# A change to a kernel

A Trainium2 kernel in raw Bass. Each change is traced through the code before it is run; then its result is given, and at the end why.

## The inputs

The reference program's inputs, by name, type and shape:

~~~text
L0_attn_hidden_states: float32 [16, 512, 128]
L0_attn_Wq: float32 [128, 128]
L0_attn_bq: float32 [128]
L0_attn_Wk: float32 [128, 128]
L0_attn_bk: float32 [128]
L0_attn_Wv: float32 [128, 128]
L0_attn_bv: float32 [128]
L0_attn_Wo: float32 [128, 128]
L0_attn_bo: float32 [128]
L0_attn_rel_bias: float32 [32, 16]
L0_ffn_W1: float32 [8, 128, 512]
L0_ffn_b1: float32 [8, 512]
L0_ffn_W2: float32 [8, 512, 128]
L0_ffn_b2: float32 [8, 128]
L0_ffn_Wg: float32 [128, 8]
L0_ffn_bg: float32 [8]
~~~

## The kernel

This version passes the check below. Parts that the changes do not touch are left out, as marked.

~~~python
from contextlib import ExitStack
import numpy as np
import concourse.bass as bass
from concourse import mybir
from concourse.alu_op_type import AluOpType as ALU
F32 = mybir.dt.float32
BF16 = mybir.dt.bfloat16
F16 = mybir.dt.float16
I32 = mybir.dt.int32
U32 = mybir.dt.uint32
ACT = mybir.ActivationFunctionType
AXX = mybir.AxisListType.X
P = 128
S = 512
D = 128
H = 16
HD = D // H
T = S // P
BUCKETS = 32
FAR = 59
HALF = 64
# ... lines 22 to 26 left out
UH = 8
# ... lines 28 to 35 left out
NEWTON = 3
LN_STEPS = 4 + 3 * NEWTON
E = 8
TOPK = 2
# ... lines 40 to 43 left out
ROW = D + 4
ID_COL, W_COL = D, D + 1
C_IDS = 0
# ... lines 47 to 50 left out
C_IOTA = C_PADID + TJ
DEEP = 4
class Seq:
    def __init__(self, i, p):
        self.i, self.p, self.b = i, p, 2 * i + p
    def next(self, k):
        return Seq(self.i + (self.p + k) // 2, (self.p + k) % 2)
    @property
    def known(self):
        return isinstance(self.b, int)
def layer(nc, ctx, nb, io, out):
    sb = lambda name, shape, dt: ctx.enter_context(nc.sbuf_tensor(name, shape, dt))
    pb = lambda name, shape, dt: ctx.enter_context(nc.psum_tensor(name, shape, dt))
    sem = lambda name: ctx.enter_context(nc.semaphore(name))
# ... lines 65 to 67 left out
    ntiles = TOPK * tokens // TILE + E - 1
    ntiles += -ntiles % DEEP
    numbers_w = C_IOTA + ntiles
    wq = sb("wq", [P, D], F32)
    wk = sb("wk", [P, D], F32)
    wv = sb("wv", [P, D], F32)
    wo = sb("wo", [P, D], F32)
# ... lines 75 to 81 stand in the diff
    rel = sb("rel", [BUCKETS, H], F32)
    stacks = sb("stacks", [P, 4, 2, UH, S], BF16)
    qst = [stacks[0:ROWS2, n, 0] for n in range(4)]
    kst = [stacks[0:ROWS2, n, 1] for n in range(4)]
    pt = [sb(f"pt{n}", [P, 4, T, S], F32) for n in range(2)]
    vp = [sb(f"vp{n}", [P, T, H, 32], F32) for n in range(2)]
    band2 = sb("band2", [P, H, BW], F16)
    band1 = sb("band1", [P, H, B1W], F16)
    xin = [sb(f"xin{n}", [P, T, D], F32) for n in range(2)]
    xres = sb("xres", [P, T, D], F32)
    x2 = sb("x2", [P, T, D], F32)
    xn = sb("xn", [P, T, D], F32)
# ... lines 94 to 100 left out
    ctxt = sb("ctxt", [P, S], F32)
    den = sb("den", [P, S // HD], F32)
    rden = sb("rden", [P, S // HD], F32)
    rdenb = sb("rdenb", [P, S], F32)
    stats, mv, ln_a, ln_y, ln_t = (
# ... lines 106 to 116 left out
    numbers = sb("numbers", [P, numbers_w], F32)
    order = sb("order", [P, 2, P], BF16)
    rows = sb("rows", [P, T, TOPK, ROW], F32)
# ... lines 120 to 131 left out
    token_base = sb("token_base", [P, 1], F32)
# ... lines 133 to 152 left out
    misc = pb("misc", [P, S], F32)
# ... lines 154 to 175 left out
    before = cut(0, 1024, ntiles * E).rearrange("p (n e) -> p n e", e=E)
# ... lines 177 to 194 left out
    b1rows = vp[0][0:NPARTS].rearrange("s t h c -> s (t h c)").bitcast(BF16)
# ... lines 196 to 198 left out
    yp = [pvp[:, 0:TJ * D].rearrange("p (j d) -> p j d", j=TJ), misc[:, 0:TJ * D].rearrange("p (j d) -> p j d", j=TJ)]
    bias_consts_in = sem("bias_consts_in")
    consts_in = sem("consts_in")
    ones_set = sem("ones_set")
# ... lines 203 to 207 left out
    bias_out = sem("bias_out")
    toep_in = sem("toep_in")
    bias_chain = sem("bias_chain")
    steps_set = sem("steps_set")
    steps_out = [sem(f"steps_out{n}") for n in range(2)]
    static_in = [sem(f"static_in{n}") for n in range(2)]
# ... lines 214 to 219 stand in the diff
    misc_full = sem("misc_full")
    misc_free = sem("misc_free")
    parts_chain = sem("parts_chain")
    qk_parts = sem("qk_parts")
    qk_out = [sem(f"qk_out{n}") for n in range(2)]
    stack_in = [sem(f"stack_in{n}") for n in range(4)]
# ... lines 226 to 233 left out
    pv_done = sem("pv_done")
# ... lines 235 to 239 left out
    norm_in = sem("norm_in")
    ctxt_set = sem("ctxt_set")
# ... lines 242 to 244 left out
    ln2_chain = sem("ln2_chain")
    rows_set = sem("rows_set")
# ... lines 247 to 251 left out
    dispatched = sem("dispatched")
# ... lines 253 to 258 left out
    base_set = sem("base_set")
# ... lines 260 to 274 left out
    y_out = sem("y_out")
    w1_in = [sem(f"w1_in{n}") for n in range(DEEP)]
    rows_doubled = sem("rows_doubled")
    dummy_out = sem("dummy_out")
    dispatch_started = sem("dispatch_started")
    stats_seen = sem("stats_seen")
# ... lines 281 to 289 stand in the diff
        jobs = list(SLOT)
        if b == 0:
            jobs = [j for j in jobs if j not in ("out", "rowst")]
        if b < 2:
            jobs = [j for j in jobs if j not in ("gate", "rank")]
        if b + 2 > LAST:
            jobs = [j for j in jobs if j not in ("xt", "q", "k")]
# ... lines 297 to 299 left out
    def misc_count(seq, job):
        if not seq.known:
            return len(PROLOGUE) + len(slot_jobs(0)) + len(slot_jobs(1)) + len(SLOT) * (seq.b - 2) + SLOT.index(job) + 1
        before = len(PROLOGUE) + sum(len(slot_jobs(b)) for b in range(min(seq.b, nb)))
        return before + (TAIL if seq.b > LAST else slot_jobs(seq.b)).index(job) + 1
    def out_count(seq):
        return misc_count(seq.next(1), "out")
    def head_no(seq, h):
        return H * seq.b + h
    def slots(emit, eng):
# ... lines 310 to 331 left out
    def at_least(eng, sem_, value, from_):
        if not isinstance(from_, int) or from_ >= 0:
            eng.wait_ge(sem_, value)
    by_tile = lambda ap: ap.rearrange("(j p) r -> p j r", p=P)
    def experts_loads(sp):
        sp.wait_ge(pv_done, 4 * T * nb)
        sp.dma_start(b2rows.rearrange("s (e f) -> s e f", e=E)[:, :, 0:D], b_scr[:, E * DFF:].rearrange("s (e d) -> s e d", e=E)).then_inc(brow_in, 16)
# ... lines 339 to 346 left out
        sp.wait_ge(dispatched, 16 * TOPK * T * nb)
# ... lines 348 to 415 left out
    def experts_functions(act):
        act.wait_ge(tables_set, 1)
        def copy_rows(n, k):
            act.wait_ge(xgt_full, n + 1)
            at_least(act, h_full, n - 1, n - 2)
            nc.scalar.copy(xgt[k % 2], xgtp[k % 2]).then_inc(xgt_set, 1)
# ... lines 422 to 438 left out
                    functions(n + 2, (k + 2) % DEEP)
        tile_loop(turn, act)
    def chain_on(eng, sem_, before):
        done = [0]
        def link(ins):
            done[0] += 1
# ... lines 445 to 450 stand in the diff
            eng.wait_ge(qk_out[k], 16 * seq.b).then_inc(split_started, 1)
        base = 6 * seq.b + 3 * k
        eng.tensor_copy(parts[:, 0, :], src[:]).then_inc(parts_chain, 1)
        eng.wait_ge(parts_chain, base + 1)
        eng.tensor_tensor(rest[:], src[:], parts[:, 0, :], ALU.subtract).then_inc(parts_chain, 1)
        eng.wait_ge(parts_chain, base + 2).then_inc(split_started, 1)
        eng.tensor_copy(parts[:, 1, :], rest[:]).then_inc(parts_chain, 1)
        eng.wait_ge(parts_chain, base + 3)
        eng.tensor_tensor(parts[:, 2, :], rest[:], parts[:, 1, :], ALU.subtract).then_inc(qk_parts, 1)
    def experts_vectors(dve):
        link = chain_on(dve, table_chain, 0)
        link(nc.vector.tensor_copy(tab_pad, counts[:])).then_inc(pads_set, 1)
        link(nc.vector.tensor_tensor(cnt, counts[:], numbers[:, C_BASE:C_BASE + E], ALU.subtract))
        link(nc.vector.tensor_scalar(cnt, cnt, 1.0 / TILE, None, ALU.mult))
        wide = (P, E, per_expert)
        link(nc.vector.tensor_tensor(few, numbers[:, C_IOTA:C_IOTA + per_expert].rearrange("p (o n) -> p o n", o=1).to_broadcast(wide),
                                     cnt.rearrange("p (e o) -> p e o", o=1).to_broadcast(wide), ALU.is_lt))
        link(nc.vector.tensor_reduce(tcount, few, AXX, ALU.add))
        link(nc.vector.memset(one8, 1.0))
        link(nc.vector.tensor_tensor_scan(tsum, one8, tcount, 0.0, ALU.mult, ALU.add))
# ... lines 471 to 487 left out
        nc.vector.tensor_tensor(tab_row, tab_r, tab_t, ALU.add).then_inc(tables_set, 1)
# ... lines 489 to 493 left out
        def activations(n, k):
            dve.wait_ge(functions_set, n + 1)
            nc.vector.scalar_tensor_tensor(tanh[k % 2], tanh[k % 2], tab_silu[:, bass.ds(n, 1)], hp[k % 2], ALU.add, ALU.mult).then_inc(silu_set, 1)
            dve.wait_ge(silu_set, n + 1)
            at_least(dve, y_full, n - 1, n - 2)
            nc.vector.scalar_tensor_tensor(acts[k % 2], tanh[k % 2], 0.5, gelu[k % 2], ALU.mult, ALU.add).then_inc(acts_set, 1)
        def weigh(n, k):
            dve.wait_ge(y_full, n + 1)
            at_least(dve, y_out, 32 * (n - 1), n - 2)
            for j in range(TJ):
                ins = nc.vector.tensor_scalar(yw[k % 2][:, j, :], yp[k % 2][:, j, :], wts[k][:, j:j + 1], None, ALU.mult)
            ins.then_inc(y_set, 1)
# ... lines 506 to 519 left out
    def experts_scatters(pool):
        pool.wait_ge(x2_out, 16 * nb)
        pool.wait_ge(dummy_out, 16)
        def turn(m):
            for k in range(DEEP):
# ... lines 525 to 527 left out
                for j in range(TJ):
                    pool.indirect_dma_start(out, bass.IndirectOffsetOnAxis(ids[k][:, j:j + 1], 0), yw[k % 2][:, j, :], None, compute_op=ALU.add).then_inc(y_out, 16)
# ... lines 530 to 532 left out
    def _(sp):
        for dst, src in ((rel[:], io["rel"]), (onehot, io["onehot"]), (stepmask, io["stepmask"])):
            sp.dma_start(dst, src).then_inc(bias_consts_in, 16)
        def load_x(seq):
            if not (seq.known and seq.b < 2):
                sp.wait_ge(xn_set, seq.b - 1)
            sp.dma_start(xin[seq.p][:], io["x"][bass.ds(seq.b, 1)].rearrange("o (t p) d -> p (o t) d", p=P)).then_inc(x_in[seq.p], 16)
# ... lines 540 to 544 left out
        def load_stack(seq, half):
            buf = 2 * seq.p + half
            if not (seq.known and seq.b < 2):
                sp.wait_ge(s2_full, 2 * (H * (seq.b - 2) + UH * (half + 1)))
            for k in range(2):
                sp.wait_ge(qk_out[k], 16 * (seq.b + 1))
            for i in range(NPARTS):
                for j in range(NPARTS):
                    r = HD * (NPARTS * i + j)
                    for dst, which, part in ((qst, 0, i), (kst, 1, j)):
                        src = qk_scr[seq.p][which, part].rearrange("(h d) s -> d h s", d=HD)
                        sp.dma_start(dst[buf][r:r + HD], src[:, UH * half:UH * half + UH, :]).then_inc(stack_in[buf], 16)
# ... lines 557 to 559 left out
        load_x(Seq(0, 0))
        load_x(Seq(0, 1))
        static_rows = io["kstatic"].rearrange("r (o s) -> r o s", o=1).to_broadcast((ROWS2 - STACK, UH, S))
        sp.wait_ge(dummy_set, 1)
        sp.dma_start(by_tile(out[tokens:]), padrows[:, :, 0:D]).then_inc(dummy_out, 16)
        for dst, src in ((ident[:], io["ident"]), (wq[:], io["wq"]), (wk[:], io["wk"]),
                         (bq[:], io["bq"].rearrange("(p o) -> p o", o=1)), (bk[:], io["bk"].rearrange("(p o) -> p o", o=1))):
# ... lines 567 to 573 stand in the diff
        sp.dma_start(toep1, bass.AP(bias_scr.tensor, FWD, [[1, P], [S, H], [1, B1W]])).then_inc(toep_in, 16)
        for lo in (0, HALF):
            sp.dma_start(toep2[lo:lo + HALF], bass.AP(bias_scr.tensor, 0, [[1, HALF], [S, H], [1, BW]])).then_inc(toep_in, 16)
        for half in range(2):
            sp.wait_ge(steps_set, half + 1)
            for buf in (half, half + 2):
                sp.dma_start(qst[buf][STACK:ROWS1], steprows).then_inc(steps_out[half], 16)
            if half == 0:
                sp.dma_start(kst[0][STACK:ROWS2], static_rows).then_inc(static_in[0], 16)
                store_parts(Seq(0, 0))
                load_stack(Seq(0, 0), 0)
        for buf in range(1, 4):
            sp.dma_start(kst[buf][STACK:ROWS2], static_rows).then_inc(static_in[1], 16)
        load_stack(Seq(0, 0), 1)
        for dst, src in ((wg[:], io["wg"]), (order[:], io["order"]), (wo[:], io["wo"]),
                         (bg[:], io["bg"].rearrange("(o e) -> o e", o=1).to_broadcast((P, E))),
                         (bo[:], io["bo"].rearrange("(o d) -> o d", o=1).to_broadcast((P, D)))):
            sp.dma_start(dst, src).then_inc(late_consts_in, 16)
        sp.wait_ge(pads_set, 1)
        sp.dma_start(by_tile(disp[E * region:]), padrows[:]).then_inc(padded, 16)
        sp.dma_start(b1col[:], io["b1"].rearrange("e (a f) -> (e a) f", a=P // E)).then_inc(bcol_in, 16)
        sp.dma_start(b2col[:], io["b2"].rearrange("e (a d) -> (e a) d", a=P // E)).then_inc(bcol_in, 16)
# ... lines 596 to 601 left out
        def slot(seq):
            prev, nxt, inp = seq.next(-1), seq.next(1), seq.next(2)
            first = seq.known and seq.b == 0
            last = seq.known and seq.b == LAST
            inputs = not (seq.known and seq.b + 2 > LAST)
            if inputs:
                load_x(inp)
            if not first:
                if not (seq.known and seq.b == 1):
                    sp.wait_ge(misc_free, out_count(seq.next(-2)))
                sp.dma_start(xres[:], io["x"][bass.ds(prev.b, 1)].rearrange("o (t p) d -> p (o t) d", p=P)).then_inc(xres_in, 16)
# ... lines 613 to 626 left out
        def finish_ctx(seq):
# ... lines 628 to 631 left out
            sp.dma_start(den[:], heads[:, HD, :].rearrange("h (j n) -> h j n", j=HD)).then_inc(den_in, 16)
            sp.dma_start(ctxt[:], heads[:, 0:HD, :]).then_inc(norm_in, 16)
# ... lines 634 to 636 left out
            sp.dma_start(rdenb[:], rden_scr[seq.p].rearrange("(h o j) n -> h o (j n)", j=HD, o=1).to_broadcast((H, HD, S))).then_inc(norm_in, 16)
        def store_x2(seq):
            sp.wait_ge(misc_free, out_count(seq))
            sp.dma_start(out[0:tokens].rearrange("(b t p) d -> b p t d", p=P, t=T)[bass.ds(seq.b, 1)].rearrange("o p t d -> p (o t) d"),
                         x2[:]).then_inc(x2_out, 16)
        def load_expert_weights():
            sp.wait_ge(s2_full, 2 * H * LAST)
            sp.wait_ge(bcol_out, 32)
            sp.wait_ge(pv_done, 4 * T * LAST)
            sp.dma_start(b1rows, b_scr[:, 0:E * DFF]).then_inc(brow_in, 16)
            sp.dma_start(w1.rearrange("d (e f) -> d e f", e=E), io["w1"].rearrange("e d f -> d e f")).then_inc(w_in, 16)
            sp.dma_start(w2.rearrange("f (e d) -> f e d", d=D), io["w2"].rearrange("e (t f) d -> f (e t) d", f=P)).then_inc(w_in, 16)
        slots(slot, sp)
        end = Seq(LAST // 2, LAST % 2)
        sp.wait_ge(misc_free, out_count(Seq((LAST - 1) // 2, (LAST - 1) % 2)))
        sp.dma_start(xres[:], io["x"][LAST:LAST + 1].rearrange("o (t p) d -> p (o t) d", p=P)).then_inc(xres_in, 16)
# ... lines 653 to 658 left out
    def _(pe):
        filled = [0]
        def open_misc(count):
            if not (isinstance(count, int) and count == 1):
                pe.wait_ge(misc_free, count - 1)
        def job_xt(seq, count):
            open_misc(count)
            pe.wait_ge(xn_set, seq.b + 1)
            for t in range(T):
                mm = nc.tensor.transpose(misc[:, P * t:P * t + P], xn[:, t, :], ident[:])
            mm.then_inc(misc_full, 1)
        def job_project(seq, count, w, xt_count):
            open_misc(count)
            pe.wait_ge(misc_free, xt_count)
            nc.tensor.matmul(misc[:], w[:], xnt[seq.p][:], start=True, stop=True).then_inc(misc_full, 1)
        def job_v(seq, count):
# ... lines 675 to 677 left out
            mm.then_inc(misc_full, 1)
        def job_m(seq, half, count):
            open_misc(count)
            pe.wait_ge(s1_free, 4 * (head_no(seq, UH * half) + UH))
            nc.tensor.transpose(misc[0:UH * T, 0:P], negm[half][:], ident[:]).then_inc(misc_full, 1)
        def job_out(seq, count):
            open_misc(count)
            pe.wait_ge(ctxt_set, seq.b + 1)
            for t in range(T):
                mm = nc.tensor.matmul(misc[:, D * t:D * t + D], ctxt[:, P * t:P * t + P], wo[:], start=True, stop=True)
            mm.then_inc(misc_full, 1)
        def job_rowst(seq, count):
            open_misc(count)
            pe.wait_ge(rows_set, seq.b + 1)
            for t in range(T):
                mm = nc.tensor.transpose(misc[:, P * t:P * t + P], rows[:, t, 0, 0:D], ident[:])
            mm.then_inc(misc_full, 1)
        def job_gate(seq, count):
# ... lines 696 to 698 left out
            mm.then_inc(misc_full, 1)
        def job_rank(seq, count):
            open_misc(count)
            pe.wait_ge(chosen_set, seq.b + 1)
            for t in range(T + 1):
                dst = misc[:, E * t:E * t + E]
# ... lines 705 to 708 left out
            mm.then_inc(misc_full, 1)
# ... lines 710 to 723 left out
        def exp_scores(seq, h, pair):
# ... lines 725 to 730 left out
            for j in range(2):
# ... lines 732 to 734 left out
                for g in range(2):
                    q0 = P * t + HALF * g
# ... lines 737 to 739 left out
        def weigh_values(seq, h):
# ... lines 741 to 749 left out
            mm.then_inc(pv_done, 1)
        pe.wait_ge(bias_consts_in, 48)
        nc.tensor.matmul(s2p[0][0:H, 0, :], rel[:], onehot, start=True, stop=True).then_inc(bias_ps, 1)
        nc.tensor.matmul(s2p[1][0:STEPS, 0, 0:H], onehot[:, 0:1].to_broadcast((BUCKETS, STEPS)), rel[:], start=True, stop=True).then_inc(bias_ps, 1)
        pe.wait_ge(proj_in, 5 * 16)
        for n in range(2):
            s = Seq(0, n)
            k = PROLOGUE.index(f"xt{n}") + 1
# ... lines 758 to 762 left out
                job_v(s, k + 3)
        pe.wait_ge(static_in[0], 16)
        pe.wait_ge(steps_out[0], 32)
        pe.wait_ge(band1_set, 1)
        for h in range(UH):
            max_scores(Seq(0, 0), h, range(T))
# ... lines 769 to 774 stand in the diff
            max_scores(Seq(0, 0), h, range(T))
        def slot(seq):
            prev, nxt, inp = seq.next(-1), seq.next(1), seq.next(2)
            first = seq.known and seq.b == 0
            last = seq.known and seq.b == LAST
            inputs = not (seq.known and seq.b + 2 > LAST)
            for h in range(H):
# ... lines 782 to 785 left out
                if h == 0 and not (seq.known and seq.b < 2):
                    job_gate(seq.next(-2), misc_count(seq, "gate"))
                if h == 2 and not (seq.known and seq.b < 2):
                    job_rank(seq.next(-2), misc_count(seq, "rank"))
                if h == 4:
                    job_m(seq, 1, misc_count(seq, "m_mid"))
                if h == 6 and not last:
                    job_v(nxt, misc_count(seq, "v"))
                if inputs:
# ... lines 795 to 815 left out
        end = Seq(LAST // 2, LAST % 2)
        for h in range(4):
            weigh_values(end, h + 12)
        job_gate(end.next(-1), misc_count(end.next(1), "gate_a"))
        job_rank(end.next(-1), misc_count(end.next(1), "rank_a"))
        job_out(end, out_count(end))
        job_rowst(end, misc_count(end.next(1), "rowst"))
        job_gate(end, misc_count(end.next(1), "gate_b"))
        job_rank(end, misc_count(end.next(1), "rank_b"))
        experts_products(pe)
    @block.scalar
    def _(act):
        def copy_xt(seq, count):
            act.wait_ge(misc_full, count)
            nc.scalar.copy(xnt[seq.p][:], misc[:]).then_inc(misc_free, 1)
        def copy_q(seq, count):
            act.wait_ge(misc_full, count)
            if not (seq.known and seq.b == 0):
                act.wait_ge(qk_parts, 2 * seq.b - 1)
            nc.scalar.activation(q32[:], misc[:], ACT.Identity, bias=bqs[:], scale=HD ** -0.5).then_inc(misc_free, 1)
        def copy_k(seq, count):
            act.wait_ge(misc_full, count)
# ... lines 838 to 843 stand in the diff
        def gate_exponent(seq):
            act.wait_ge(gate_diff, seq.b + 1)
            nc.scalar.activation(gate_e[:], gate_d[:], ACT.Exp).then_inc(gate_exp, 1)
        def store_maxima(seq, half):
            act.wait_ge(m_parts, 2 * seq.b + half + 1)
            act.dma_start(m_scr[half].rearrange("s g n -> g s n"), mparts[half][:]).then_inc(m_out[half], 16)
        def load_maxima(seq, half):
            buf = 2 * seq.p + half
            act.wait_ge(m_out[half], 16 * (seq.b + 1))
            if not (seq.known and seq.b < 2):
                act.wait_ge(s2_full, 2 * (H * (seq.b - 2) + UH * (half + 1)))
            act.dma_start(qst[buf][ROWS1:ROWS2].rearrange("s h n -> s (h n)"),
                          m_scr[half].rearrange("s g n -> s (g n)")).then_inc(m_in[buf], 16)
        def copy_ctx(seq, g):
            n = 4 * seq.b + g
            act.wait_ge(pv_done, 4 * (n + 1))
            if not (seq.known and n < 2):
                act.wait_ge(ctx_out[g % 2], 16 * (2 * seq.b + g // 2))
            nc.scalar.copy(ctxu[g % 2][:], pvp[:]).then_inc(ctx_copied, 1)
        act.wait_ge(bias_ps, 1)
        nc.scalar.copy(bias_rows, s2p[0][0:H, 0, :]).then_inc(bias_sb, 1)
        act.wait_ge(proj_in, 5 * 16)
        nc.scalar.mul(bqs[:], bq[:], HD ** -0.5).then_inc(bqs_set, 1)
        act.wait_ge(bqs_set, 1)
        for n in range(2):
            k = PROLOGUE.index(f"xt{n}") + 1
# ... lines 870 to 875 stand in the diff
        act.wait_ge(steps_out[1], 32)
        act.wait_ge(bias_out, 16)
        store_maxima(Seq(0, 0), 0)
        load_maxima(Seq(0, 0), 0)
        def slot(seq):
            prev, nxt, inp = seq.next(-1), seq.next(1), seq.next(2)
            first = seq.known and seq.b == 0
            last = seq.known and seq.b == LAST
            inputs = not (seq.known and seq.b + 2 > LAST)
            for h in range(H):
                g = 4 * seq.b + h // 4
                if h % 4 == 0 and not (seq.known and g < 2):
                    act.wait_ge(pv_done, 4 * (g - 1))
                for pair in range(2):
                    act.wait_ge(s2_full, 2 * head_no(seq, h) + pair + 1)
# ... lines 891 to 896 stand in the diff
                            copy_q(inp, misc_count(seq, "q"))
                        if inputs and h == 10:
                            copy_k(inp, misc_count(seq, "k"))
                        if h == 15 and not first:
                            copy_rowst(prev, misc_count(seq, "rowst"))
                        if h == 1 and not (seq.known and seq.b < 2):
                            gate_exponent(seq.next(-2))
# ... lines 904 to 907 left out
                        if h == 13 and not last:
                            store_maxima(nxt, 0)
                        if h == 14 and not last:
                            load_maxima(nxt, 0)
                    if pair == 0 and h % 4 == 0:
                        if h >= 8:
                            copy_ctx(seq, h // 4 - 2)
                        elif not first:
                            copy_ctx(prev, h // 4 + 2)
        slots(slot, act)
        end = Seq(LAST // 2, LAST % 2)
# ... lines 919 to 925 left out
    def _(dve):
        def chain_of(sem_, before):
            return chain_on(dve, sem_, before)
        def measure(n, src, link):
            for t in range(T):
                ins = nc.vector.bn_stats(stats[n][:, t, :], src[:, t, :])
            link(ins).then_inc(stats_seen, 1)
            for t in range(T):
                ins = nc.vector.bn_aggr(mv[n][:, t, :], stats[n][:, t, :])
            link(ins)
        def guess(n, link):
            a, y = ln_a[n], ln_y[n]
            link(nc.vector.tensor_scalar(a[:], mv[n][:, :, 1], EPS, None, ALU.add))
            link(nc.vector.tensor_scalar(y[:].bitcast(I32), a[:].bitcast(I32), -0.5, RSQRT_SEED, ALU.mult, ALU.add))
        def newton(n, link):
            a, y, yy = ln_a[n], ln_y[n], ln_t[n]
            link(nc.vector.scalar_tensor_tensor(yy[:], y[:], -0.5, y[:], ALU.mult, ALU.mult))
            link(nc.vector.tensor_tensor(yy[:], yy[:], a[:], ALU.mult))
# ... lines 944 to 949 stand in the diff
            guess(0, link)
            newton(0, link)
        def ln1_refine(seq):
# ... lines 953 to 973 stand in the diff
            guess(1, link)
            newton(1, link)
        def ln2_refine(seq):
# ... lines 977 to 994 stand in the diff
            dve.wait_ge(misc_full, count)
            nc.vector.tensor_tensor(logits[:], misc[:, 0:T * E].rearrange("p (t e) -> p t e", t=T),
                                    bg[:].rearrange("p (o e) -> p o e", o=1).to_broadcast((P, T, E)), ALU.add).then_inc(misc_free, 1)
            dve.wait_ge(misc_free, count).then_inc(logits_seen, 1)
            for t in range(T):
                ins = nc.vector.max(top[:, t, :], logits[:, t, :])
            link(ins)
            nc.vector.tensor_tensor(gate_d[:], top[:, :, 1], top[:, :, 0], ALU.subtract).then_inc(gate_diff, 1)
        def choose(seq):
            link = chain_of(gate_chain, GATE_STEPS * seq.b + 1)
            for t in range(T):
                ins = nc.vector.max_index(topi[:, t, :], top[:, t, :], logits[:, t, :])
            link(ins)
            link(nc.vector.tensor_copy(choice[:], topi[:, :, 0:TOPK]))
            link(nc.vector.tensor_tensor(
                chosen[:], choice[:].rearrange("p t (c o) -> p (t c) o", o=1).to_broadcast((P, T * TOPK, E)),
                numbers[:, C_IOTA8:C_IOTA8 + E].rearrange("p (o e) -> p o e", o=1).to_broadcast((P, T * TOPK, E)),
                ALU.is_equal))
            both = chosen[:].rearrange("p (t c) e -> p t c e", c=TOPK)
            nc.vector.tensor_tensor(chosenb[:], both[:, :, 0, :], both[:, :, 1, :], ALU.add).then_inc(chosen_set, 1)
        def weigh_choices(seq):
            dve.wait_ge(gate_exp, seq.b + 1)
            n = GATE_STEPS * seq.b + 4
            def step(k, ins):
                ins.then_inc(gate_chain, 1)
                dve.wait_ge(gate_chain, n + k)
            step(1, nc.vector.tensor_scalar(gate_s[:], gate_e[:], 1.0, None, ALU.add))
            step(2, nc.vector.reciprocal(rows[:, :, 0, W_COL], gate_s[:]))
            step(3, nc.vector.tensor_tensor(rows[:, :, 1, W_COL], rows[:, :, 0, W_COL], gate_e[:], ALU.mult))
        def place_rows(seq, count):
            n = GATE_STEPS * seq.b + 7
            def step(k, ins):
                ins.then_inc(gate_chain, 1)
                dve.wait_ge(gate_chain, n + k)
            dve.wait_ge(misc_full, count)
            step(1, nc.vector.tensor_tensor(place[:], misc[:, 0:T * E].rearrange("p (t e) -> p t e", t=T),
                                            counts[:].rearrange("p (o e) -> p o e", o=1).to_broadcast((P, T, E)), ALU.add))
            nc.vector.tensor_tensor(counts[:], counts[:], misc[:, T * E:(T + 1) * E], ALU.add).then_inc(misc_free, 1)
            step(2, nc.vector.tensor_tensor(picked[:].rearrange("p (t c) e -> p t c e", c=TOPK), chosen[:].rearrange("p (t c) e -> p t c e", c=TOPK),
                                            place[:].rearrange("p t (o e) -> p t o e", o=1).to_broadcast((P, T, TOPK, E)), ALU.mult))
            step(3, nc.vector.tensor_reduce(slot_f[:], picked[:], AXX, ALU.add))
# ... lines 1036 to 1048 stand in the diff
            dve.wait_ge(misc_full, count)
            if not (seq.known and seq.b == 0):
                dve.wait_ge(m_out[half], 16 * seq.b)
            nc.vector.tensor_copy(parts[:, 0, :], src).then_inc(m_chain, 1)
            dve.wait_ge(m_chain, 2 * u + 1)
            nc.vector.tensor_tensor(mrest[:], src, parts[:, 0, :], ALU.subtract).then_inc(misc_free, 1)
            dve.wait_ge(misc_free, count)
            nc.vector.tensor_copy(parts[:, 1, :], mrest[:]).then_inc(m_chain, 1)
            dve.wait_ge(m_chain, 2 * u + 2)
            nc.vector.tensor_tensor(parts[:, 2, :], mrest[:], parts[:, 1, :], ALU.subtract).then_inc(m_parts, 1)
        def take_maxima(seq, h, tiles=range(T)):
            half = h // UH
            for t in tiles:
                dve.wait_ge(s1_full, 4 * head_no(seq, h) + t + 1)
                nc.vector.tensor_reduce(negm[half][:, (h % UH) * T + t:(h % UH) * T + t + 1], s1p[t % 2][:], AXX,
                                        ALU.max, negate=True).then_inc(s1_free, 1)
        def invert_sums(seq):
            dve.wait_ge(den_in, 16 * (seq.b + 1))
            if not (seq.known and seq.b == 0):
                dve.wait_ge(rden_out, 16 * seq.b)
            nc.vector.reciprocal(rden[:], den[:]).then_inc(rden_set, 1)
        def add_residual(seq, count):
            dve.wait_ge(misc_full, count)
# ... lines 1072 to 1077 stand in the diff
        def link(ins):
            chain[0] += 1
            ins.then_inc(bias_chain, 1)
            dve.wait_ge(bias_chain, chain[0])
        nc.vector.memset(token_base[:], 0.0)
        nc.vector.memset(rows[:], 0.0)
        nc.vector.memset(padrows[:], 0.0).then_inc(dummy_set, 1)
        layernorm_rows(Seq(0, 0))
        dve.wait_ge(bias_ps, 2)
        dve.wait_ge(bias_consts_in, 48)
        link(nc.vector.tensor_copy(delta[:], s2p[1][0:STEPS, 0, 0:H]))
        link(nc.vector.tensor_copy(dparts[:, 0, :], delta[:]))
        link(nc.vector.tensor_tensor(drest[:], delta[:], dparts[:, 0, :], ALU.subtract))
        link(nc.vector.tensor_copy(dparts[:, 1, :], drest[:]))
        link(nc.vector.tensor_tensor(dparts[:, 2, :], drest[:], dparts[:, 1, :], ALU.subtract))
        link(nc.vector.tensor_scalar(dsel[:], dparts[:, 0, :], stepmask[:, S:S + 1], None, ALU.mult))
        for s in (1, 2):
            link(nc.vector.scalar_tensor_tensor(dsel[:], dparts[:, s, :], stepmask[:, S + s:S + s + 1], dsel[:], ALU.mult, ALU.add))
        for half in range(2):
            if half:
                k = PROLOGUE.index("q0") + 1
                split(dve, Seq(0, 0), 0, k, q32, qparts)
                split(dve, Seq(0, 0), 1, k + 1, k32, kparts)
                dve.wait_ge(steps_out[0], 32)
            for hh in range(UH):
                h = UH * half + hh
                ins = nc.vector.tensor_scalar(steprows[:, hh, :], stepmask[:, 0:S], dsel[:, h:h + 1], None, ALU.mult)
            ins.then_inc(steps_set, 1)
        dve.wait_ge(toep_in, 48)
# ... lines 1107 to 1113 stand in the diff
        layernorm_rows(Seq(0, 1))
        for h in range(UH):
            take_maxima(Seq(0, 0), h)
        for h in range(UH, LEAD):
# ... lines 1118 to 1123 stand in the diff
            first = seq.known and seq.b == 0
            last = seq.known and seq.b == LAST
            routed = not (seq.known and seq.b < 2)
            inputs = not (seq.known and seq.b + 2 > LAST)
            for h in range(H):
                lead = ahead(seq, h)
                if lead:
                    take_maxima(*lead, (0, 1))
                if routed:
                    if h == 1:
                        choose(seq.next(-2))
                    if h == 2:
                        weigh_choices(seq.next(-2))
                if inputs:
                    if h == 5:
                        ln1_measure(inp)
                    if h == 6:
                        ln1_refine(inp)
                if not first:
                    if h == 7:
                        invert_sums(prev)
                    if h == 12:
# ... lines 1146 to 1153 stand in the diff
                    if h == 0:
                        take_top(seq.next(-2), misc_count(seq, "gate"))
                    if h == 2:
                        place_rows(seq.next(-2), misc_count(seq, "rank"))
                if h == 4:
                    split_m(seq, 1, misc_count(seq, "m_mid"))
# ... lines 1160 to 1170 stand in the diff
                    if h == 11:
# ... lines 1172 to 1179 stand in the diff
        choose(end.next(-1))
# ... lines 1181 to 1192 stand in the diff
        place_rows(end, misc_count(end.next(1), "rank_b"))
        experts_vectors(dve)
    @block.gpsimd
    def _(pool):
        for n in range(2):
# ... lines 1198 to 1218 stand in the diff
            steps = 0
            for src, lo, hi in ((b1col, 0, nb1), (b2col, nb1, (E * DFF + E * D) // P)):
                r = brest[:, 0:hi - lo]
                for n, (o, i0, i1) in enumerate(((bcols[:, 0, lo:hi], src[:], None), (r, src[:], bcols[:, 0, lo:hi]),
                                                 (bcols[:, 1, lo:hi], r, None), (bcols[:, 2, lo:hi], r, bcols[:, 1, lo:hi]))):
                    ins = pool.tensor_copy(o, i0) if i1 is None else pool.tensor_tensor(o, i0, i1, ALU.subtract)
                    ins.then_inc(bcol_chain, 1)
# ... lines 1226 to 1229 left out
        for step, (dst, args) in enumerate((
                (band2[:], (toep2, 1.0 / BIAS_SCALE, None, ALU.mult)),
                (toep2[HALF:P], (toep2[HALF:P], 1.0 / BIAS_SCALE, None, ALU.mult)))):
            pool.tensor_scalar(dst, *args).then_inc(band2_chain, 1)
            pool.wait_ge(band2_chain, step + 1)
        pool.tensor_tensor(toep2[HALF:P], toep2[HALF:P], band2[HALF:P], ALU.subtract).then_inc(band2_chain, 1)
        pool.wait_ge(band2_chain, 3)
        pool.tensor_scalar(band2[HALF:P], toep2[HALF:P], LOW_SCALE, None, ALU.mult).then_inc(band_set, 1)
        pool.wait_ge(band_set, 1)
        k = PROLOGUE.index("q1") + 1
        split(pool, Seq(0, 1), 0, k, q32, qparts)
        split(pool, Seq(0, 1), 1, k + 1, k32, kparts)
        split_biases()
        pool.wait_ge(late_consts_in, 5 * 16)
        def slot(seq):
            prev, nxt, inp = seq.next(-1), seq.next(1), seq.next(2)
            first = seq.known and seq.b == 0
            last = seq.known and seq.b == LAST
            inputs = not (seq.known and seq.b + 2 > LAST)
            if not (seq.known and seq.b < 2):
# ... lines 1250 to 1264 stand in the diff
    d = np.arange(S)
    f = np.maximum(d, 1).astype(np.float32) / np.float32(16)
    large = 16 + (np.log(f) / np.float32(np.log(4.0)) * np.float32(16)).astype(np.int32)
    return np.where(d < 16, d, np.minimum(large, BUCKETS - 1))
def constants(nb):
    bf16 = mybir.dt.np(BF16)
    tokens = nb * S
    region = tokens + TILE
    ntiles = TOPK * tokens // TILE + E - 1
    ntiles += -ntiles % DEEP
    numbers = np.zeros((P, C_IOTA + ntiles), np.float32)
    lane = np.arange(P)
    numbers[:, C_IDS:C_IOTA8] = lane[:, None] + P * np.arange(T)
    numbers[:, C_IOTA8:C_SIGN] = np.arange(E)
    numbers[:, C_SIGN:C_BASE] = 1 - 2 * (np.arange(E) % 2)
    numbers[:, C_BASE:C_PADID] = region * np.arange(E)
    numbers[:, C_PADID:C_IOTA] = tokens + lane[:, None] + P * np.arange(TJ)
    numbers[:, C_IOTA:] = np.arange(ntiles)
# ... lines 1283 to 1314 left out
def kernel(**inputs):
# ... lines 1316 to 1321 left out
    io = {name: nc.dram_tensor(f"in_{name}", a.shape, mybir.dt.from_np(a.dtype), kind="ExternalInput").ap()
# ... lines 1323 to 1327 left out
~~~

## The check

Each version is built for the chip and then run in the instruction-level simulator with its race detector on. The run must end, and the outputs must be finite and agree with the reference within bounds. A version can fail by a data race, a semaphore race, a deadlock, NaN or inf, wrong values, a read of memory that it has not written, or a refusal by the build. The simulator fills memory that was never written with NaN and refuses most reads of bytes that still belong to an earlier tile.

## Change 1, to the kernel above

~~~diff
--- before.py
+++ after.py
@@ -75,7 +75,7 @@
     bq = sb("bq", [P, 1], F32)
     bqs = sb("bqs", [P, 1], F32)
     bk = sb("bk", [P, 1], F32)
-    bv = sb("bv", [P, D], F32)
+    bv = sb("bv", [P, 1], F32)
     bo = sb("bo", [P, D], F32)
     ident = sb("ident", [P, P], F32)
     pick = sb("pick", [P, 3, P], F16)
@@ -214,6 +214,7 @@
     late_consts_in = sem("late_consts_in")
     band_set = sem("band_set")
     bqs_set = sem("bqs_set")
+    bo_set = sem("bo_set")
     x_in = [sem(f"x_in{n}") for n in range(2)]
     ln_chain = sem("ln_chain")
     xn_set = sem("xn_set")
@@ -281,9 +282,10 @@
     logits_seen = sem("logits_seen")
     split_started = sem("split_started")
     add_started = sem("add_started")
+    apply_started = sem("apply_started")
     double_started = sem("double_started")
     LAST = nb - 1
-    PROLOGUE = ["xt0", "q0", "k0", "v0", "xt1", "q1", "k1", "m0"]
+    PROLOGUE = ["xt0", "q0", "k0", "v0", "xt1", "q1", "k1", "bias", "m0"]
     SLOT = ["gate", "rank", "m_mid", "v", "xt", "q", "k", "out", "m_end", "rowst"]
     TAIL = ["gate_a", "rank_a", "out", "rowst", "gate_b", "rank_b"]
     def slot_jobs(b):
@@ -445,6 +447,32 @@
             ins.then_inc(sem_, 1)
             return eng.wait_ge(sem_, before + done[0])
         return link
+    def ln1_apply(eng, seq):
+        eng.wait_ge(ln_chain, LN_STEPS * (seq.b + 1))
+        if not (seq.known and seq.b == 0):
+            before = seq.next(-1)
+            count = 1 if before.known and before.b == 0 else (
+                5 if before.known and before.b == 1 else misc_count(before.next(-2), "xt"))
+            eng.wait_ge(misc_full, count).then_inc(apply_started, 1)
+        for t in range(T):
+            ins = eng.tensor_scalar(xn[:, t, :], xin[seq.p][:, t, :], mv[0][:, t, 0:1], ln_y[0][:, t:t + 1],
+                                    ALU.subtract, ALU.mult)
+        ins.then_inc(xn_set, 1)
+    def ln2_apply(eng, seq):
+        eng.wait_ge(ln2_chain, LN_STEPS * (seq.b + 1))
+        if not (seq.known and seq.b == 0):
+            eng.wait_ge(base_set, seq.b)
+            eng.wait_ge(dispatched, 16 * TOPK * T * seq.b).then_inc(apply_started, 1)
+        for t in range(T):
+            eng.tensor_scalar(rows[:, t, 0, 0:D], x2[:, t, :], mv[1][:, t, 0:1], ln_y[1][:, t:t + 1],
+                              ALU.subtract, ALU.mult)
+        eng.tensor_scalar(rows[:, :, :, ID_COL], numbers[:, C_IDS:C_IDS + T].rearrange("p (t o) -> p t o", o=1).to_broadcast((P, T, TOPK)),
+                          token_base[:], None, ALU.add).then_inc(rows_set, 1)
+        eng.wait_ge(rows_set, seq.b + 1).then_inc(apply_started, 1)
+        eng.tensor_scalar(token_base[:], token_base[:], float(S), None, ALU.add).then_inc(base_set, 1)
+    def normalise(eng, seq):
+        eng.wait_ge(norm_in, 32 * (seq.b + 1))
+        eng.tensor_tensor(ctxt[:], ctxt[:], rdenb[:], ALU.mult).then_inc(ctxt_set, 1)
     def split(eng, seq, k, count, src, parts):
         eng.wait_ge(misc_free, count)
         if not (seq.known and seq.b == 0):
@@ -567,7 +595,7 @@
             sp.dma_start(dst, src).then_inc(proj_in, 16)
         sp.wait_ge(bias_sb, 1)
         sp.dma_start(bias_scr, bias_rows).then_inc(bias_out, 16)
-        for dst, src in ((wv[:], io["wv"]), (bv[:], io["bv"].rearrange("(o d) -> o d", o=1).to_broadcast((P, D))),
+        for dst, src in ((wv[:], io["wv"]), (bv[:], io["bv"].rearrange("(p o) -> p o", o=1)),
                          (pick[:], io["pick"].rearrange("k p n -> p k n")), (numbers[:], io["numbers"])):
             sp.dma_start(dst, src).then_inc(consts_in, 16)
         sp.wait_ge(bias_out, 16)
@@ -769,6 +797,8 @@
         pe.wait_ge(static_in[1], 48)
         pe.wait_ge(steps_out[1], 32)
         pe.wait_ge(late_consts_in, 5 * 16)
+        open_misc(PROLOGUE.index("bias") + 1)
+        nc.tensor.matmul(misc[:, 0:D], bv[:].to_broadcast((P, P)), wo[:], start=True, stop=True).then_inc(misc_full, 1)
         pe.wait_ge(band_set, 1)
         job_m(Seq(0, 0), 0, len(PROLOGUE))
         for h in range(UH, LEAD):
@@ -838,6 +868,13 @@
             if not (seq.known and seq.b == 0):
                 act.wait_ge(qk_parts, 2 * seq.b)
             nc.scalar.activation(k32[:], misc[:], ACT.Identity, bias=bk[:], scale=1.0).then_inc(misc_free, 1)
+        def copy_v(seq, count):
+            act.wait_ge(misc_full, count)
+            if seq.known and seq.b == 0:
+                act.wait_ge(ones_set, 1)
+            if not (seq.known and seq.b < 2):
+                act.wait_ge(pv_done, 16 * (seq.b - 1))
+            nc.scalar.copy(vp[seq.p][:, :, :, 0:HD], misc[:].rearrange("p (t h d) -> p t h d", t=T, h=H)).then_inc(misc_free, 1)
         def copy_rowst(seq, count):
             act.wait_ge(misc_full, count)
             nc.scalar.copy(rowst[:], misc[:]).then_inc(misc_free, 1)
@@ -870,6 +907,8 @@
             copy_xt(Seq(0, n), k)
             copy_q(Seq(0, n), k + 1)
             copy_k(Seq(0, n), k + 2)
+            if n == 0:
+                copy_v(Seq(0, 0), k + 3)
         act.wait_ge(band1_set, 1)
         act.wait_ge(band_set, 1)
         act.wait_ge(steps_out[0], 32)
@@ -891,6 +930,8 @@
                     nc.scalar.activation(pt[(h // 4) % 2][:, h % 4, 2 * pair:2 * pair + 2, :], s2p[pair][:],
                                          ACT.Exp).then_inc(exp_done, 1)
                     if pair == 1:
+                        if not last and h == 6:
+                            copy_v(nxt, misc_count(seq, "v"))
                         if inputs and h == 8:
                             copy_xt(inp, misc_count(seq, "xt"))
                         if inputs and h == 9:
@@ -944,6 +985,8 @@
             link(nc.vector.scalar_tensor_tensor(y[:], yy[:], 1.5, y[:], ALU.add, ALU.mult))
         def ln1_measure(seq):
             dve.wait_ge(x_in[seq.p], 16 * (seq.i + 1))
+            if not (seq.known and seq.b == 0):
+                dve.wait_ge(xn_set, seq.b)
             measure(0, xin[seq.p], chain_of(ln_chain, LN_STEPS * seq.b))
         def ln1_guess(seq):
             link = chain_of(ln_chain, LN_STEPS * seq.b + 2)
@@ -953,21 +996,14 @@
             link = chain_of(ln_chain, LN_STEPS * seq.b + 7)
             for _ in range(NEWTON - 1):
                 newton(0, link)
-        def ln1_apply(seq):
-            if not (seq.known and seq.b == 0):
-                before = seq.next(-1)
-                count = 1 if before.known and before.b == 0 else (
-                    5 if before.known and before.b == 1 else misc_count(before.next(-2), "xt"))
-                dve.wait_ge(misc_full, count)
-            for t in range(T):
-                ins = nc.vector.tensor_scalar(xn[:, t, :], xin[seq.p][:, t, :], mv[0][:, t, 0:1], ln_y[0][:, t:t + 1],
-                                              ALU.subtract, ALU.mult)
-            ins.then_inc(xn_set, 1)
         def layernorm_rows(seq):
-            for stage in (ln1_measure, ln1_guess, ln1_refine, ln1_apply):
+            for stage in (ln1_measure, ln1_guess, ln1_refine):
                 stage(seq)
+            ln1_apply(dve, seq)
         def ln2_measure(seq, count):
             dve.wait_ge(misc_free, count)
+            if not (seq.known and seq.b == 0):
+                dve.wait_ge(rows_set, seq.b)
             measure(1, x2, chain_of(ln2_chain, LN_STEPS * seq.b))
         def ln2_guess(seq):
             link = chain_of(ln2_chain, LN_STEPS * seq.b + 2)
@@ -977,18 +1013,6 @@
             link = chain_of(ln2_chain, LN_STEPS * seq.b + 7)
             for _ in range(NEWTON - 1):
                 newton(1, link)
-        def ln2_apply(seq, half):
-            if half == 0 and not (seq.known and seq.b == 0):
-                dve.wait_ge(dispatched, 16 * TOPK * T * seq.b)
-            for t in (2 * half, 2 * half + 1):
-                nc.vector.tensor_scalar(rows[:, t, 0, 0:D], x2[:, t, :], mv[1][:, t, 0:1], ln_y[1][:, t:t + 1],
-                                        ALU.subtract, ALU.mult)
-            if half:
-                nc.vector.tensor_scalar(rows[:, :, :, ID_COL], numbers[:, C_IDS:C_IDS + T].rearrange("p (t o) -> p t o", o=1).to_broadcast((P, T, TOPK)),
-                                        token_base[:], None, ALU.add).then_inc(rows_set, 1)
-                dve.wait_ge(rows_set, seq.b + 1)
-                nc.vector.tensor_scalar(token_base[:], token_base[:], float(S), None, ALU.add).then_inc(base_set, 1)
-                dve.wait_ge(base_set, seq.b + 1)
         GATE_STEPS = 10
         def take_top(seq, count):
             link = chain_of(gate_chain, GATE_STEPS * seq.b)
@@ -1036,13 +1060,6 @@
             if not (seq.known and seq.b == 0):
                 dve.wait_ge(dispatched, 16 * TOPK * T * seq.b)
             nc.vector.tensor_copy(slot_i[:], slot_f[:]).then_inc(slots_set, 1)
-        def add_v_bias(seq, count):
-            dve.wait_ge(misc_full, count)
-            if not (seq.known and seq.b < 2):
-                dve.wait_ge(pv_done, 16 * (seq.b - 1))
-            nc.vector.tensor_tensor(vp[seq.p][:, :, :, 0:HD], misc[:].rearrange("p (t h d) -> p t h d", t=T, h=H),
-                                    bv[:].rearrange("p (o h d) -> p o h d", o=1, h=H).to_broadcast((P, T, H, HD)),
-                                    ALU.add).then_inc(misc_free, 1)
         def split_m(seq, half, count):
             u = 2 * seq.b + half
             parts, src = mparts[half], misc[0:UH * T, 0:P]
@@ -1072,6 +1089,7 @@
             dve.wait_ge(xres_set, seq.b + 1)
             if not (seq.known and seq.b == 0):
                 dve.wait_ge(x2_out, 16 * seq.b)
+                dve.wait_ge(rows_set, seq.b)
             nc.vector.tensor_tensor(x2[:].rearrange("p t d -> p (t d)"), misc[:], xres[:].rearrange("p t d -> p (t d)"),
                                     ALU.add).then_inc(misc_free, 1)
         chain = [0]
@@ -1107,7 +1125,6 @@
         link(nc.vector.tensor_scalar(band1[:], toep1, 1.0 / BIAS_SCALE, None, ALU.mult))
         nc.vector.memset(band1[HALF:P, :, P:B1W], 0.0).then_inc(band1_set, 1)
         dve.wait_ge(consts_in, 4 * 16)
-        add_v_bias(Seq(0, 0), PROLOGUE.index("v0") + 1)
         nc.vector.tensor_copy(counts[:], numbers[:, C_BASE:C_BASE + E])
         dve.wait_ge(dummy_out, 16)
         nc.vector.tensor_copy(padrows[:, :, ID_COL], numbers[:, C_PADID:C_PADID + TJ]).then_inc(pads_set, 1)
@@ -1118,6 +1135,9 @@
             take_maxima(Seq(0, 0), h)
             if h == UH:
                 dve.wait_ge(late_consts_in, 5 * 16)
+                dve.wait_ge(misc_full, PROLOGUE.index("bias") + 1)
+                nc.vector.tensor_tensor(bo[:], bo[:], misc[:, 0:D], ALU.add).then_inc(bo_set, 1)
+                dve.wait_ge(bo_set, 1).then_inc(misc_free, 1)
                 split_m(Seq(0, 0), 0, len(PROLOGUE))
         def slot(seq):
             prev, nxt, inp = seq.next(-1), seq.next(1), seq.next(2)
@@ -1146,8 +1166,6 @@
                         ln2_measure(prev, misc_count(seq, "out"))
                     if h == 13:
                         ln2_guess(prev)
-                    if h == 14:
-                        ln2_apply(prev, 0)
                 if lead:
                     take_maxima(*lead, (2, 3))
                 if routed:
@@ -1160,11 +1178,7 @@
                 if inputs:
                     if h == 5:
                         ln1_guess(inp)
-                    if h == 7:
-                        ln1_apply(inp)
                 if not last:
-                    if h == 6:
-                        add_v_bias(nxt, misc_count(seq, "v"))
                     if h == 12:
                         split_m(nxt, 0, misc_count(seq, "m_end"))
                 if not first:
@@ -1172,8 +1186,6 @@
                         add_residual(prev, misc_count(seq, "out"))
                     if h == 13:
                         ln2_refine(prev)
-                    if h == 14:
-                        ln2_apply(prev, 1)
         slots(slot, dve)
         end = Seq(LAST // 2, LAST % 2)
         take_top(end.next(-1), misc_count(end.next(1), "gate_a"))
@@ -1181,12 +1193,12 @@
         weigh_choices(end.next(-1))
         place_rows(end.next(-1), misc_count(end.next(1), "rank_a"))
         invert_sums(end)
+        normalise(dve, end)
         add_residual(end, out_count(end))
         ln2_measure(end, out_count(end))
         ln2_guess(end)
         ln2_refine(end)
-        for half in range(2):
-            ln2_apply(end, half)
+        ln2_apply(dve, end)
         take_top(end, misc_count(end.next(1), "gate_b"))
         choose(end)
         weigh_choices(end)
@@ -1198,21 +1210,21 @@
             ins = pool.memset(vp[n][:, :, :, HD:32], 1.0)
         ins.then_inc(ones_set, 1)
         def add_out_bias(seq):
+            if seq.known and seq.b == 0:
+                pool.wait_ge(bo_set, 1)
             pool.wait_ge(xres_in, 16 * (seq.b + 1))
             pool.tensor_tensor(xres[:], xres[:], bo[:].rearrange("p (o d) -> p o d", o=1).to_broadcast((P, T, D)),
                                ALU.add).then_inc(xres_set, 1)
-        def dispatch(seq):
+        def double_rows(seq):
             pool.wait_ge(rows_set, seq.b + 1).then_inc(double_started, 1)
             pool.tensor_copy(rows[:, :, 1, 0:D], rows[:, :, 0, 0:D]).then_inc(rows_doubled, 1)
+        def dispatch(seq):
             pool.wait_ge(rows_doubled, seq.b + 1)
             pool.wait_ge(slots_set, seq.b + 1).then_inc(dispatch_started, 1)
             for t in range(T):
                 for c in range(TOPK):
                     k = TOPK * t + c
                     pool.indirect_dma_start(disp, bass.IndirectOffsetOnAxis(slot_i[:, k:k + 1], 0), rows[:, t, c, :], None).then_inc(dispatched, 16)
-        def normalise(seq):
-            pool.wait_ge(norm_in, 32 * (seq.b + 1))
-            pool.tensor_tensor(ctxt[:], ctxt[:], rdenb[:], ALU.mult).then_inc(ctxt_set, 1)
         def split_biases():
             nb1 = E * DFF // P
             pool.wait_ge(bcol_in, 32)
@@ -1250,15 +1262,21 @@
                 dispatch(seq.next(-2))
             if not first:
                 add_out_bias(prev)
-                normalise(prev)
+            if inputs:
+                ln1_apply(pool, inp)
+            if not first:
+                normalise(pool, prev)
             if inputs:
                 split(pool, inp, 0, misc_count(seq, "q"), q32, qparts)
                 split(pool, inp, 1, misc_count(seq, "k"), k32, kparts)
+            if not first:
+                ln2_apply(pool, prev)
+                double_rows(prev)
         slots(slot, pool)
         end = Seq(LAST // 2, LAST % 2)
+        add_out_bias(end)
         dispatch(end.next(-1))
-        add_out_bias(end)
-        normalise(end)
+        double_rows(end)
         dispatch(end)
         experts_scatters(pool)
 def buckets():
~~~

### Trace

**Step 1. Inventory, in the diff's order.**
- `bv` shrinks from [P, D] to [P, 1].
- New semaphores are `bo_set` and `apply_started`.
- `PROLOGUE` gains `"bias"` before `"m0"`, which moves every later `misc` count by one.
- `ln1_apply`, `ln2_apply` and `normalise` become functions that take an engine. They touch `xn`, `rows`, `token_base`, `ctxt`.
- The SP load of `bv` becomes one value per partition.
- PE gains a bias matmul into `misc[:, 0:D]`.
- ACT gains `copy_v`, in the prologue and at h == 6.
- DVE: `ln1_measure` also waits on `xn_set`. `ln2_measure` and `add_residual` also wait on `rows_set`. `add_v_bias` and the DVE apply stages in the slot go.
- The DVE prologue adds `misc` into `bo`, then increments `bo_set` and `misc_free`.
- The DVE tail gains `normalise`. Pool takes `ln1_apply`, `ln2_apply` and `double_rows`, and `add_out_bias` waits on `bo_set`.

**Step 2. The arithmetic of the bias and its operands.** Is dropping the V bias legal? Normalised weights sum to one, so bv passes unchanged to the context, and out gains bv @ wo. The matmul computes `lhsT.T @ rhs`. The stationary operand `bv[:].to_broadcast((P, P))` has K = 128 rows, each repeated over 128 columns, and `wo` is the moving operand. Row m of the result is sum_k bv[k]·wo[k, d], the same in every partition, which fits `bo` [P, D]. The output is 128 fp32 columns, inside one 2 KiB bank. The DVE add takes one PSUM input, `misc`, and one SBUF input, `bo`, which is legal.

**Step 3. Who writes the operands before PE reads them?** `wo` is under `pe.wait_ge(late_consts_in, 5 * 16)`, which stands directly above. `bv` is under `consts_in`, together with `wv`. The PE wait for it would stand in the omitted lines before `job_v`, so that point is not settled by print, though SP issues all of `consts_in` before the late loads.

**Step 4. The new numbering of `misc`.** The counts are xt0 1, q0 2, k0 3, v0 4, xt1 5, q1 6, k1 7, bias 8, m0 9. The literal 5 in `ln1_apply` for xt1 still holds. Consumers: ACT frees 1, 2, 3, then 4 through `copy_v(Seq(0, 0), k + 3)`, then 5, 6, 7. DVE frees 8 by the bias add and 9 by `split_m`. One increment exists per count, so totals agree. What remains is whether each consumer can be reached.

**Step 5. ACT in the prologue.** `copy_v` waits `misc_full` 4 and `ones_set` 1. Pool's first instructions are the memsets that give `ones_set`, and no Pool wait precedes them in print. PE fills v0 after k0, so ACT passes and `misc_free` reaches 4. DVE's `layernorm_rows(Seq(0, 1))` needs `misc_full` 1 and `ln_chain` 13·2 = 26, made of 2 + 2 + 9 links per sequence, so it also passes. xt1, q1 and k1 bring `misc_free` to 7.

**Step 6. PE from head 0 to the lead heads.** The order on PE is:
- `for h in range(UH): max_scores(Seq(0, 0), h, range(T))`, heads 0 to 7;
- waits for `static_in[1]`, `steps_out[1]`, `late_consts_in`;
- `open_misc(8)`, which waits `misc_free` ≥ 7 and passes;
- the bias matmul, giving `misc_full` 8;
- `pe.wait_ge(band_set, 1)`;
- `job_m(Seq(0, 0), 0, len(PROLOGUE))`, whose `open_misc(9)` waits `misc_free` ≥ 8;
- only then `for h in range(UH, LEAD): max_scores(...)`, head 8 onward.

The six lines between the two `max_scores` loops are exactly the omitted 769 to 774 shown as diff context, so no head-8 score can hide there.

**Step 7. DVE over the same stretch.** Heads 0 to 7 use `s1_full` values 1 to 32. Then `for h in range(UH, LEAD):` begins with `take_maxima(Seq(0, 0), h)` at h = 8. Its first wait is `dve.wait_ge(s1_full, 4 * head_no(seq, h) + t + 1)` = 4·8 + 0 + 1 = 33. The added bias lines stand below it in program order, under `if h == UH:`. Only after four tiles of head 8 does DVE reach `misc_full` 8, the add, `bo_set`, and `dve.wait_ge(bo_set, 1).then_inc(misc_free, 1)`.

**Step 8. Does the cycle close?** PE waits in `open_misc(9)` for `misc_free` 8. The eighth increment is the one after DVE's bias add. DVE cannot reach it before `s1_full` 33, and the 33rd score tile is issued by PE after `job_m`. Could another engine supply the eighth increment? ACT's next `misc_free` comes from slot jobs, which need PE to fill `misc` again. Pool increments `misc_free` nowhere in print. Could `LEAD` be no larger than `UH`, so that the loops are empty? Then `split_m(Seq(0, 0), 0, ...)` would never run in the version that passes, although later jobs need m0 freed, so h = 8 is run.

Before the change, `job_m` was count 8 and waited for only 7, all freed by ACT. PE then went on to head 8 while `misc` stayed full, and DVE took head 8 before splitting m0. The inserted job turns that harmless order into a circular wait.

**Step 9. Anything earlier that would fail first?** Pool's `bo_set` wait is in slot 0 or later, and Pool's new `ln1_apply` is in the slot as well. The `then_inc` on the DVE wait after `bo_set` is sound, because the wait sees the add's completion increment. The PE output bank of the bias job was drained by ACT's k1 copy (`misc_free` 7). The matmul's width mismatch with `misc[:, 0:D]` does not exist, since D = 128. No printed access before the stall looks unordered.

**Step 10. The remaining moved blocks, briefly.** `ln1_measure` waits `xn_set` ≥ b before overwriting `mv[0]`, which covers Pool's read. `add_residual` and `ln2_measure` wait `rows_set` ≥ b, which covers Pool's reads of `x2` and `mv[1]`. `rows_set` sits on the last of five Pool instructions. Whether it covers the earlier ones on every Q7 core rests on the cores each working their share in order. `dispatch` still waits `rows_doubled`. These are run only after the prologue, which is not passed.

**Step 11. Weighing.** The circular wait of step 8 is certain on every schedule: PE holds at `misc_free` ≥ 8 and DVE holds at `s1_full` ≥ 33. The doubts of steps 3 and 10 are weaker, and step 10's lie behind the stall. The forecast is a deadlock in the prologue, before the first slot.

Verdict before the run: it deadlocks (chance of passing: 3 in 100).

### Result

The version deadlocked.

~~~text
DeadlockException: Deadlock detected!
simulate(): machine quiescent with 9 timeline(s) still parked — deadlock:
  Core 0: ACT waits for DVE, DVE waits for PE, PE waits for ACT.
  The program has branches, so an instruction said to be still to come may never run.
  Core 0: ACT is stuck at I-6023 (DMACopy, kernel.py:886): m_parts (Sem136) is 0 and must be >= 1. DVE I-7428 (TensorTensor, kernel.py:1075) would add 1, but comes 10 instructions after I-7410, where DVE is stuck; 11 more instructions would add to it.
  Core 0: DVE is stuck at I-7410 (TensorReduce, kernel.py:1080): s1_full (Sem134) is 32 and must be >= 33. PE I-1388 (Matmult, kernel.py:750) would add 1, but comes 4 instructions after I-1383, where PE is stuck; 351 more instructions would add to it.
  Core 0: PE is stuck at I-1383 (EventSemaphore, just before kernel.py:710): misc_free (Sem125) is 7 and must be >= 8. ACT I-6057 (TensorCopy, kernel.py:877) would add 1, but comes 17 instructions after I-6023, where ACT is stuck; 53 more instructions would add to it.
  Core 0: SP is stuck at I-187 (DMACopy, kernel.py:587): ctx_copied (Sem147) is 0 and must be >= 1. ACT I-6068 (TensorCopy, kernel.py:899) would add 1, but comes 23 instructions after I-6023, where ACT is stuck; 23 more instructions would add to it.
  Core 0: PL is stuck at I-9772 (EventSemaphore, just before kernel.py:458): ln_cha
~~~

## Trying a fix

Step 8 found it: PE is parked at `misc_free` 7 of 8, DVE at `s1_full` 32 of 33; ACT's wait for `m_parts` 1 follows from these. The bias add must free `misc` before DVE takes head 8.

~~~diff
--- before.py
+++ after.py
@@ -1132,11 +1132,11 @@
         for h in range(UH):
             take_maxima(Seq(0, 0), h)
+        dve.wait_ge(late_consts_in, 5 * 16)
+        dve.wait_ge(misc_full, PROLOGUE.index("bias") + 1)
+        nc.vector.tensor_tensor(bo[:], bo[:], misc[:, 0:D], ALU.add).then_inc(bo_set, 1)
+        dve.wait_ge(bo_set, 1).then_inc(misc_free, 1)
         for h in range(UH, LEAD):
             take_maxima(Seq(0, 0), h)
             if h == UH:
-                dve.wait_ge(late_consts_in, 5 * 16)
-                dve.wait_ge(misc_full, PROLOGUE.index("bias") + 1)
-                nc.vector.tensor_tensor(bo[:], bo[:], misc[:, 0:D], ALU.add).then_inc(bo_set, 1)
-                dve.wait_ge(bo_set, 1).then_inc(misc_free, 1)
                 split_m(Seq(0, 0), 0, len(PROLOGUE))
         def slot(seq):
~~~

After head 7 PE needs no further DVE maxima to issue the bias matmul, so DVE can add it and raise `misc_free` to 8. PE then fills m0 as count 9 and issues head 8. The late loads already gate PE there, so the moved wait adds no cycle. The remaining risk is a fault in the moved slot work on Pool and ACT, which the stall hid; its printed waits look ordered. Chance of passing: 83 in 100.

The patched version passed the check.

The pass confirms that freeing the bias job before head 8 breaks the stall, and no second fault showed behind it under the simulator; the patched version was not run on a chip. The patch cures the fault and keeps the whole change. No other printed place shows the slip.

## Why change 1 failed

Each engine runs its own stream and stops at an unmet wait, so an increment behind that wait cannot help to satisfy it.

Before the change, every job that m0 had to wait for was freed by ACT or, for `v0`, by DVE ahead of head 8. That is why `split_m` could safely follow head 8. The message draws PE as waiting for ACT, since it names ACT's `copy_v` (kernel.py:877) as a later increment of `misc_free`. That copy needs a `v` job which PE fills only after m0; the increment due eighth is DVE's, behind its wait for head 8. A chip would hang too (not run).

The trace in hindsight. Steps 6 to 8 decided it, and their counts of 8, 9, 32 and 33 hold.

Step 8 is false in "waited for only 7, all freed by ACT". Before the change ACT freed six, and DVE freed `v0` through `add_v_bias(Seq(0, 0), ...)`.

Step 10 is false in saying that the moved blocks "are run only after the prologue, which is not passed". DVE had run `ln1_measure`, with its new wait, and `ln1_apply` in its own prologue through `layernorm_rows(Seq(0, 1))`. Pool had passed its own prologue and was stuck at a wait whose printed name begins `ln_cha`, which fits the first wait of the moved `ln1_apply`.

Step 3 rested on left-out lines for the `bv` wait. Step 8 inferred that head 8 is run, and the message confirms it by DVE's wait. The patched version shows no fault in step 3's read or in step 10's moved waits under the simulator.

To carry over. When a job is inserted into a shared buffer's counted sequence, find the engine that frees it. Check that this free comes, in that engine's program order, before any wait that needs, directly or through another engine, work that the producer issues only after its next open of the buffer.
